# A change to a kernel

A Trainium2 kernel in raw Bass. Each change is traced through the code before it is run; then its result is given, and at the end why.

## The inputs

The reference program's inputs, by name, type and shape:

~~~text
x: float32 [8, 256, 128]
cond_64: float32 [8, 64]
mask_BxS_bf1: bool [8, 256]
L0_cond_g_norm: float32 [128]
L0_cond_Wq: float32 [128, 1024]
L0_cond_Wkv: float32 [128, 128]
L0_cond_q_scale: float32 [64]
L0_cond_k_scale: float32 [64]
L0_cond_null_attn_bias: float32 [16]
L0_cond_w0: float32 [1, 128]
L0_cond_b0: float32 [128]
L0_cond_g0: float32 [128]
L0_cond_w1: float32 [128, 128]
L0_cond_b1: float32 [128]
L0_cond_g1: float32 [128]
L0_cond_w2: float32 [128, 16]
L0_cond_b2: float32 [16]
L0_cond_Wout: float32 [1024, 128]
L0_cond_g_out: float32 [128]
L0_ffn_clip_x: float32 [1]
L0_ffn_clip_down: float32 [1]
L0_ffn_w_gate: float32 [352, 128]
L0_ffn_w_up: float32 [352, 128]
L0_ffn_w_down: float32 [128, 352]
~~~

## The kernel

This version passes the check below. Parts that the changes do not touch are left out, as marked.

~~~python
from contextlib import ExitStack
import concourse.bass as bass
from concourse import mybir
F32 = mybir.dt.float32
F32R = mybir.dt.float32r
BF16 = mybir.dt.bfloat16
I8 = mybir.dt.int8
I32 = mybir.dt.int32
U8 = mybir.dt.uint8
U16 = mybir.dt.uint16
ALU = mybir.AluOpType
ACT = mybir.ActivationFunctionType
AX = mybir.AxisListType
P = 128
B, N, C = 8, 256, 128
H, D = 16, 64
HP = H // 2
I = 352
# ... lines 19 to 24 left out
NEG = -1.0e38
KEYS1 = N + 2
# ... lines 27 to 30 left out
GB = 4
# ... lines 32 to 34 left out
        self.at = at
# ... lines 36 to 42 left out
        self.made = c + 1 if 4 <= c + 1 < GB * B else None
# ... lines 44 to 52 left out
def heads(at):
    b, h = at // GB, at % GB * GH
    return [(b * H + h + i, b % 2, h + i) for i in range(GH)]
# ... lines 56 to 58 left out
LOOP = GB * B - 2
def over_groups(group):
    for at in range(LOOP):
        group(Group(at))
def build(nc, x, cond, mask, g_norm, Wq, Wkv, q_scale, k_scale, null_bias, w0, b0, g0, w1, b1, g1, w2, b2,
          Wout, g_out, clip_x, clip_down, w_gate, w_up, w_down, out):
    table_dram = nc.dram_tensor("relative_table", [H, TABW], F32, kind="Internal")
    with ExitStack() as ctx:
        def sb(name, shape, dt=F32):
            return ctx.enter_context(nc.sbuf_tensor(name, shape, dt))
        def sem(name):
            return ctx.enter_context(nc.semaphore(name))
        prob = sb("prob", [P, 2, H, KEYS])
        early = prob[:, 1, :, :].rearrange("p h k -> p (h k)")
        wq = early[:, 0:H * D]
        xT0 = early[:, H * D + 4 * C:H * D + 4 * C + N]
        hidn = early[:, H * D:H * D + 2 * C].rearrange("p (t c) -> p t c", t=2)
        late = prob[:, 0, :, :].rearrange("p h k -> p (h k)")
        wrow = late[:, 0:3 * IT * P].rearrange("p (k t c) -> p k t c", k=3, t=IT)
        ident = sb("ident", [P, P])
        identb = sb("identb", [P, P], BF16)
        neghalf = sb("neghalf", [P, 16])
        X = sb("X", [P, 2 * B, C])
        gcol = sb("gcol", [P, 1])
        wqh = sb("wqh", [P, H * D], F32R)
        wql = sb("wql", [P, H * D], F32R)
        wkv = sb("wkv", [P, 2 * D])
# ... lines 86 to 100 stand in the diff
        vcol = sb("vcol", [P, 1])
        vnull = sb("vnull", [P, HP, 2 * H])
        unull = sb("unull", [P, 2, C])
        sel = sb("sel", [P, 2])
        mask_u = sb("mask_u", [1, B * N], U8)
        mask_min = sb("mask_min", [1, 1], I32)
        mrow = sb("mrow", [1, B, KEYS1 + KEYS0], BF16)
        ones_row = sb("ones_row", [1, P], BF16)
        bias = sb("bias", [P, H, BW])
        w1s = sb("w1s", [P, C])
        w2s = sb("w2s", [P, H])
        b2c = sb("b2c", [H, 1])
        hidT = sb("hidT", [P, N])
        table = sb("table", [H, TABW])
# ... lines 115 to 143 left out
        qn = sb("qn", [P, 8, D])
        qT = [sb(f"qT{i}", [P, HP, N]) for i in range(2)]
        score = sb("score", [P, 4, KEYS])
        negmax = sb("negmax", [P, 2, H, 2])
        rowsum = sb("rowsum", [P, 2, H, 2])
        rrow = sb("rrow", [P, 2, H, 2])
        pT = sb("pT", [P, 4, 3 * P])
        pTe = sb("pTe", [P, 4, 3 * P])
        oT = sb("oT", [P, 2, HP, N])
        pnT = sb("pnT", [P, P])
        ost = sb("ost", [P, 2, 6])
        omv = sb("omv", [P, 2, 2])
        ors = sb("ors", [P, 2])
# ... lines 157 to 162 stand in the diff
        asc = sb("asc", [P, 2])
        ainv = sb("ainv", [P, 2])
        spare_o = oT[:, :, :, :].rearrange("p a k n -> p (a k n)")
        words = B * N // 4
# ... lines 167 to 172 left out
        table_load = sb("table_load", [P, 3])
# ... lines 174 to 184 left out
        bank = [two[:, i, :] for two in (front, back) for i in range(2)]
        bank += [psum(f"bank{i}", 1)[:, 0, :] for i in range(4, 8)]
        score_ps = bank[0:4]
        val_ps, q_ps, qT_ps, misc = bank[4:8]
        front_tails, back_tails = front[:, :, 3 * P:4 * P], back[:, :, 3 * P:4 * P]
        def halves(ps):
            return ps[:, 0:N].rearrange("p (t c) -> p t c", t=2)
        def y_turned(m):
            return front_tails if m < B - 2 else halves(qT_ps)
        def null_out(m):
            return (bank[3][:, 3 * P:4 * P] if m < B - 1 else qT_ps[:, 0:P])[0:2 * H, :]
        def y_out(t):
            return misc[:, t * P:t * P + P]
        gate_ps, up_ps, down_ps = bank[0:3], bank[3:6], bank[6:8]
# ... lines 199 to 205 stand in the diff
        table_pad, table_out, stored = sem("table_pad"), sem("table_out"), sem("stored")
# ... lines 207 to 213 stand in the diff
        mask_ready = sem("mask_ready")
        mlp_made, mlp_stat, mlp_aggr, mlp_eps, mlp_rstd, mlp_norm, mlp_t, mlp_a = (sem(n) for n in (
            "mlp_made", "mlp_stat", "mlp_aggr", "mlp_eps", "mlp_rstd", "mlp_norm", "mlp_t", "mlp_a"))
        table_ready = sem("table_ready")
        null_v, null_a = sem("null_v"), sem("null_a")
        null_column, null_zero = sem("null_column"), sem("null_zero")
        w_v, w_t, w_a = sem("w_v"), sem("w_t"), sem("w_a")
        ffn_w = sem("ffn_w")
        x_stat, x_aggr, x_eps, x_rstd, x_norm = (sem(n) for n in ("x_stat", "x_aggr", "x_eps", "x_rstd", "x_norm"))
        xT_done, xT_ready, xT_low, kv_done, kv_ready = (sem(n) for n in (
            "xT_done", "xT_ready", "xT_low", "kv_done", "kv_ready"))
        w_pad, unull_done, unull_ready, vnull_ready, sig_exp = (sem(n) for n in (
            "w_pad", "unull_done", "unull_ready", "vnull_ready", "sig_exp"))
        wq_high, wq_low, ld_w1 = sem("wq_high"), sem("wq_low"), sem("ld_w1")
        k_n2, k_clamp, k_rk, kz_ready, kT_done, kT_ready = (sem(n) for n in (
            "k_n2", "k_clamp", "k_rk", "kz_ready", "kT_done", "kT_ready"))
        q_done, q_sq, q_n2, q_clamp, q_rq, q_norm, qT_done, qT_ready = (sem(n) for n in (
            "q_done", "q_sq", "q_n2", "q_clamp", "q_rq", "q_norm", "qT_done", "qT_ready"))
        s_done, scored, exped, inverted, normed = (sem(n) for n in (
            "s_done", "scored", "exped", "inverted", "normed"))
        pT_done, pT_ready, o_done, oT_ready = (sem(n) for n in ("pT_done", "pT_ready", "o_done", "oT_ready"))
        pTe_ready = sem("pTe_ready")
        n_done, n_ready, y_done, y_stat, y_aggr, y_eps, y_rstd, y_norm, yT_done, yT_ready, y_max = (sem(n) for n in (
            "n_done", "n_ready", "y_done", "y_stat", "y_aggr", "y_eps", "y_rstd", "y_norm", "yT_done", "yT_ready",
            "y_max"))
        f_v, spread, xq_ready, gu_done, gate_ready, h_ready, hmax_ready, hq_ready, down_done = (
            sem(n) for n in ("f_v", "spread", "xq_ready", "gu_done", "gate_ready", "h_ready", "hmax_ready",
                             "hq_ready", "down_done"))
# ... lines 242 to 248 stand in the diff
        x_dram = x.rearrange("b (t p) c -> p (b t) c", p=P)
        out_dram = out.rearrange("b (t p) c -> p (b t) c", p=P)
        def row(v):
# ... lines 252 to 254 left out
        def line(v):
            return v.rearrange("(a c) -> a c", a=1)
        block = ctx.enter_context(nc.Block())
        @block.sync
        def _(sp):
            sp.dma_start(X[:, 0:2, :], x_dram[:, 0:2, :]).then_inc(ld_x0, 16)
            for dst, src in ((gcol[:, :], col(g_norm)), (wkv[:, :], Wkv)):
                sp.dma_start(dst, src).then_inc(ld_kv, 16)
            sp.dma_start(mask_u[:, :], mask.rearrange("(a b) n -> a (b n)", a=1)).then_inc(ld_mask, 16)
            sp.dma_start(wq[:, :], Wq).then_inc(ld_wq, 16)
            for dst, src in ((qs_row, line(q_scale)), (ks_row, line(k_scale)), (cond_row, line(cond[0])),
                             (null_row, line(null_bias))):
                sp.dma_start(dst, src).then_inc(ld_keys, 16)
            for dst, src in ((w2s[:, :], w2), (b2c[:, :], col(b2))):
                sp.dma_start(dst, src).then_inc(ld_w2, 16)
# ... lines 270 to 282 left out
            for dst, src in ((gout[:, :], col(g_out)),
                             (clips[:, 0:1], row(clip_x)), (clips[:, 1:2], row(clip_down))):
                sp.dma_start(dst, src).then_inc(ld_misc, 16)
            sp.wait_ge(w_pad, 2)
            for dst, src in ((wrow[:, 0, 0:IT - 1, :], w_gate[0:(IT - 1) * P, :].rearrange("(t p) c -> p t c", p=P)),
# ... lines 288 to 291 left out
                sp.dma_start(dst, src).then_inc(ld_ffn, 16)
# ... lines 293 to 300 left out
        def _(pool):
            pool.memset(ident[:, :], 0.0).then_inc(consts, 1)
            pool.memset(neghalf[:, :], -0.5).then_inc(consts, 1)
            pool.iota(pos_i[:, :], pattern=[[1, N]], base=0, channel_multiplier=0).then_inc(iota_done, 1)
# ... lines 305 to 312 stand in the diff
            pool.memset(vnull[:, :, :], 0.0).then_inc(consts, 1)
            pool.memset(unull[:, :, :], 0.0).then_inc(null_zero, 1)
            pool.memset(pnT[:, :], 0.0).then_inc(null_zero, 1)
            def power(src, dst, n, width, before, clamped, done, eps):
                before()
                if eps:
                    pool.tensor_scalar(src, src, EPS, 1.0, ALU.add, ALU.mult).then_inc(clamped, 1)
                else:
                    pool.tensor_scalar(src, src, 1e-24, None, ALU.max).then_inc(clamped, 1)
                pool.wait_ge(clamped, n + 1)
                pool.tensor_tensor(dst, src, neghalf[:, 0:width], ALU.pow).then_inc(done, 1)
            def x_power(n):
                power(mv[:, :, 1], rstd[:, :], n, 2, lambda: held(pool, x_aggr, 2 * (n + 1), pool_passed),
                      x_eps, x_rstd, True)
# ... lines 327 to 332 left out
            def y_power(m):
                power(omv[:, :, 1], ors[:, :], m, 2, lambda: held(pool, y_aggr, 2 * (m + 1), pool_passed),
                      y_eps, y_rstd, True)
# ... lines 336 to 343 stand in the diff
            power(kn2[:, :], rk[:, :], 0, 3, lambda: held(pool, k_n2, 2, pool_passed), k_clamp, k_rk, False)
            q_power(1, 1)
            pool.wait_ge(keys_ready, 1)
            pool.tensor_copy(bias[:, :, 0:1], nb.unsqueeze(2)).then_inc(null_column, 1)
            q_power(2, 2)
            x_power(1)
            q_power(3, 3)
            def normalise(pair):
                held(pool, inverted, pair[0][0] // 2 + 1, pool_passed)
                for _, par, h in pair:
                    for t, cols in ((1, slice(0, KEYS1)), (0, slice(KEYS1, KEYS1 + KEYS0))):
                        pool.tensor_scalar(prob[:, par, h, cols], prob[:, par, h, cols], rrow[:, par, h, t:t + 1],
                                           1.0, ALU.mult, ALU.mult).then_inc(normed, 1)
            def group(s):
                if s.turned is not None:
                    normalise(heads(s.turned)[2:4])
                if s.at == 2:
                    x_power(2)
                if s.g == 1 and s.prev is not None:
                    y_power(s.prev)
                if s.made is not None:
                    q_power(s.made, s.made % 4)
                if s.g == 3 and s.b + 3 < B:
# ... lines 367 to 377 stand in the diff
                    normalise(heads(at)[0:2])
                    normalise(heads(at)[2:4] if at == LOOP else heads(at)[2:3])
                y_power(B - 1)
            over_groups(group)
            ending()
            pool.wait_ge(f_v, 2)
            pool.tensor_scalar(sgu[:, :, :], wsc[:, 0:2, :], asc[:, 0:1], 1.0, ALU.mult, ALU.mult).then_inc(sgu_ready, 1)
            for k in range(4):
                pool.wait_ge(last_ready, 2 * (k + 1))
                pool.tensor_tensor(hT[:, IT - 1, 512 * k:512 * k + 512], last_gate[:, k % 2, :], last_up[:, k % 2, :],
                                   ALU.mult).then_inc(last_done, 1)
            pool.wait_ge(scaled, 2)
# ... lines 390 to 401 stand in the diff
                    act.wait_ge(xT_low, n - 1)
                act.copy(halves(xTh[n % 2]), ps).then_inc(xT_ready, 1)
                act.copy(halves(xTr), ps[:, ::-1, ::-1]).then_inc(xT_ready, 1)
            def kv_evac(n, ps):
                act.wait_ge(kv_done, n + 1)
                act.copy(kv[:, :, :], ps).then_inc(kv_ready, 1)
            def v_copy(n):
                if n > 1:
                    act.wait_ge(o_done, GB * (n - 1))
                act.wait_ge(kv_ready, n + 1)
                act.copy(val[n % 2][:, :, :], kv[:, :, D:2 * D]).then_inc(v_ready, 1)
            def kT_evac(n, ps):
                act.wait_ge(kT_done, n + 1)
                act.copy(kT[n % 2][:, :].rearrange("p (b k) -> p b k", b=2)[:, :, 1:P + 1], ps).then_inc(kT_ready, 1)
            def yT_evac(m):
                act.wait_ge(yT_done, m + 1)
                if m == B - 1:
                    act.wait_ge(raw_max, 1)
                act.activation(halves(yT[:, m * N:m * N + N]), y_turned(m), ACT.Copy,
                               scale=gout[:, 0:1]).then_inc(yT_ready, 1)
            def q_square(c, ps):
                act.wait_ge(q_done, c + 1)
                act.wait_ge(q_n2, c) if c > 0 else None
# ... lines 425 to 457 stand in the diff
            mask_v = mask_u[:, :].rearrange("p (b n) -> p b n", b=B)[:, :, ::-1].rearrange("p b (t k) -> p b t k", t=2)
            act.activation(keys1, mask_v, ACT.Copy, scale=-NEG, bias=NEG).then_inc(mask_ready, 1)
            act.wait_ge(ld_v, 16 * 2)
            act.wait_ge(consts, 6)
            for a in range(2):
                for t in range(2):
                    dst = vnull[a * D:a * D + D, :, :].rearrange("p k h -> p (k h)")[:, 2 * a + t::2 * H + 4]
                    act.copy(dst, vcol[a * D:a * D + D, 0:1].broadcast_to([D, HP])).then_inc(vnull_ready, 1)
            def exponent(head):
                g, par, h = head
                for t, cols in ((1, slice(0, KEYS1)), (0, slice(KEYS1, KEYS1 + KEYS0))):
# ... lines 469 to 472 left out
            def pT_evac(at, i):
# ... lines 474 to 477 left out
                act.copy(pT[:, h % 4, :], bank[i][:, 0:3 * P]).then_inc(pT_ready, 1)
# ... lines 479 to 485 left out
            def group(s):
# ... lines 487 to 513 left out
                if s.first and s.g == 1:
# ... lines 515 to 517 left out
                    for t in range(2):
                        act.activation(unull[0:2 * H, t, :], misc[0:2 * H, 0:C], ACT.Copy,
                                       scale=sel[0:2 * H, t:t + 1]).then_inc(unull_ready, 1)
# ... lines 521 to 548 left out
            for k in range(4):
                for f in range(IT):
# ... lines 551 to 554 left out
                    if f < IT - 1:
                        if n > 1:
                            act.wait_ge(h_ready, n - 1)
                        act.activation(gate[:, n % 2, :], gate_ps[f][:, :], ACT.Silu,
                                       scale=sgu[:, 0, f:f + 1]).then_inc(gate_ready, 1)
                    else:
                        if k > 1:
                            act.wait_ge(last_done, k - 1)
                        if k < 2:
                            cols = slice(512 * (k + 2), 512 * (k + 2) + 512)
                            act.wait_ge(x8, k + 3)
                            act.copy(xqb[:, cols], xq[:, cols]).then_inc(xq_ready, 1)
                        act.activation(last_gate[:, k % 2, :], gate_ps[f][:, :], ACT.Silu,
                                       scale=sgu[:, 0, f:f + 1]).then_inc(last_ready, 1)
                        act.activation(last_up[:, k % 2, :], up_ps[f][:, :], ACT.Copy,
                                       scale=sgu[:, 1, f:f + 1]).then_inc(last_ready, 1)
# ... lines 571 to 575 left out
        def _(pe):
            def xT_make(n, t, ps):
                if t == 0:
                    pe.wait_ge(x_norm, 2 * (n + 1))
                product = pe.transpose(ps[:, t, :], xn[:, t, :], ident[:, :])
                if t == 1:
                    product.then_inc(xT_done, 1)
# ... lines 583 to 602 left out
            def q_make(c, q, par, ps):
                pe.wait_ge(q_norm, c)
                for xx, ww in ((xTh, wqh), (xTh, wql), (xTl, wqh)):
                    last = pe.matmul(ps[:, :], xx[par][:, P * (q % 2):P * (q % 2) + P],
                                     ww[:, 512 * (q // 2):512 * (q // 2) + 512], start=xx is xTh and ww is wqh,
                                     stop=xx is xTl)
                last.then_inc(q_done, 1)
            def q_make_first(q):
                if q == 3:
                    pe.wait_ge(q_norm, 1)
                pe.matmul(q_ps0[q][:, :], xT0[:, P * (q % 2):P * (q % 2) + P],
                          wq[:, 512 * (q // 2):512 * (q // 2) + 512], start=True, stop=True).then_inc(q_done, 1)
            def qT_make(c):
# ... lines 616 to 618 left out
                for k in range(4):
                    head_pair = qn[:, 2 * k:2 * k + 2, :].rearrange("p a d -> p (a d)")
                    last = pe.transpose(qT_ps[:, k * P:k * P + P], head_pair, ident[:, :])
                last.then_inc(qT_done, 1)
            def keep_busy(count, ps):
                for _ in range(count):
                    pe.transpose(ps[:, 0:P], ident[:, :], ident[:, :])
            def mlp_turn(layer):
                pe.wait_ge(mlp_norm, 2 * (layer + 1))
                for t in range(2):
                    last = pe.transpose(bank[0][:, t * P:t * P + P], hidn[:, t, :], ident[:, :])
# ... lines 630 to 659 stand in the diff
            q_make_first(0)
            pe.wait_ge(wkv_ready, 1)
            for t in range(2):
                kv_make(0, t, halves(misc))
# ... lines 664 to 669 stand in the diff
            pe.wait_ge(ld_w2, 16 * 2)
            pe.wait_ge(mlp_a, 2)
            pe.matmul(bank[1][0:H, 0:N], w2s[:, :], hidT[:, :], start=True, stop=True).then_inc(mlp_made, 1)
# ... lines 673 to 675 left out
            keep_busy(4, idle)
            pe.wait_ge(kv_ready, 1)
            pe.wait_ge(kz_ready, 1)
            pe.transpose(misc[:, 2 * P:3 * P], kz[:, 2, :], ident[:, :])
            for t in range(2):
                kT_make(0, t, halves(misc))
# ... lines 682 to 688 left out
            def w_turn(k):
# ... lines 690 to 695 left out
                for t in range(IT):
                    last = pe.matmul(score_ps[k % 2][:, t * P:t * P + P], wintb[:, k, t, :], identb[:, :],
# ... lines 698 to 703 left out
            def null_output():
# ... lines 705 to 707 left out
                for k in range(HP):
                    last = pe.matmul(misc[0:2 * H, 0:C], vnull[:, k, :], wout[:, k, :], start=k == 0,
# ... lines 710 to 727 left out
            def y_null(m):
                pe.wait_ge(n_ready, m + 1)
                for t in range(2):
                    pe.matmul(y_out(t), pnT[:, :], unull[:, t, :], start=False, stop=True,
                              skip_group_check=True).then_inc(y_done, 1)
            def scores(s, pair, masked):
# ... lines 734 to 743 left out
                for t, at, c0 in ((1, 0, 0), (0, KEYS1, P + 1)):
                    for a in range(2):
                        rows = slice(a * D, a * D + D)
# ... lines 747 to 751 left out
            def values(at):
                m, g = at // GB, at % GB
                if g == 0:
                    pe.wait_ge(v_ready, m + 1)
                last_group = at == GB * B - 1
                turned = pTe if at == LOOP else pT
                ps = q_ps if last_group else val_ps
                if at > 0 and not last_group:
                    pe.wait_ge(oT_ready, at)
                for pair in range(2):
                    if at == LOOP:
                        pe.wait_ge(pTe_ready, 2 * pair + 2)
                    else:
                        pe.wait_ge(pT_ready, GH * (at - 1 if at > LOOP else at) + 2 * pair + 2)
                    for blk, c0, c1, i0 in ((1, 0, N, 0), (0, N, N + P, P)):
                        for a in range(2):
                            last = pe.matmul(ps[a * D:a * D + D, pair * N + i0:pair * N + N], val[m % 2][:, blk, :],
                                             turned[:, 2 * pair + a, c0:c1], start=blk == 1, stop=blk == 0,
                                             skip_group_check=True)
                last.then_inc(o_done, 1)
# ... lines 772 to 789 left out
            def turn(s, i):
                g, par, h = heads(s.turned)[i]
                if s.live:
                    pe.wait_ge(scored, 2 * (heads(s.at)[i][0] + 1))
                else:
                    pe.wait_ge(pTe_ready, i + 1)
                if g == H * B - 1:
                    pe.wait_ge(last_normed, 2)
                else:
                    pe.wait_ge(normed, 2 * g + 2)
                if i < 2:
                    low_make(s, i)
                if i == 3 and s.null is not None and s.live:
                    null_weights(s.null)
                for k, c0 in enumerate((KEYS1 + 1, P + 2, 1)):
                    product = pe.transpose(bank[i][:, k * P:k * P + P], prob[:, par, h, c0:c0 + P], ident[:, :])
                product.then_inc(pT_done, 1)
# ... lines 807 to 820 left out
            def ending(masked):
# ... lines 822 to 830 left out
                turn(s, 2)
                turn(s, 3)
# ... lines 833 to 836 left out
                turn(s, 0)
                turn(s, 1)
                values(LOOP - 1)
                turn(s, 2)
                turn(s, 3)
# ... lines 842 to 852 stand in the diff
                        y_products(at, pair)
                y_null(s.null)
                for k in range(3):
                    w_turn(k)
                down_scale_turn()
                keep_busy(8, q_ps)
            def group(s, masked):
                if s.at == 2:
                    first_scores(s, masked)
                    values(s.summed)
# ... lines 863 to 870 left out
                if s.at == 0:
                    for t in range(2):
                        xT_make(1, t, halves(misc))
# ... lines 874 to 879 left out
                    y_null(s.prev)
                if s.made is not None:
                    if s.made % 4 == 0:
# ... lines 883 to 888 stand in the diff
                    turn(s, 1)
                if s.quarter is not None:
                    qT_make(s.quarter)
                if s.turned is not None:
                    turn(s, 2)
                    turn(s, 3)
            def over_partitions(k):
                pe.wait_ge(f_v, 1 + 3 * k)
                pe.transpose(misc[:, 0:P], amax[:, k:k + 1].broadcast_to([P, P]), ident[:, :]).then_inc(spread, 1)
            def ffn():
# ... lines 899 to 916 left out
                for k in range(3):
# ... lines 918 to 920 left out
                    for j in range(4):
                        i0 = (4 * k + j) * P
                        for f in range(IT):
                            last = pe.matmul(down_ps[k % 2][:, j * P:j * P + P], hqb[:, f, i0:i0 + P], wT[:, 2, f, :],
# ... lines 925 to 944 left out
        def _(dve):
            def x_stats(n):
                for t in range(2):
                    dve.bn_stats(stat[:, t, :], X[:, 2 * n + t, :]).then_inc(x_stat, 1)
                held(dve, x_stat, 2 * (n + 1), dve_passed)
                for t in range(2):
                    dve.bn_aggr(mv[:, t, :], stat[:, t, :]).then_inc(x_aggr, 1)
            def x_normalise(n):
                dve.wait_ge(x_rstd, n + 1)
                dve.wait_ge(x_aggr, 2 * (n + 1))
                for t in range(2):
                    dve.tensor_scalar(xn[:, t, :], X[:, 2 * n + t, :], mv[:, t, 0:1], rstd[:, t:t + 1],
                                      ALU.subtract, ALU.mult).then_inc(x_norm, 1)
# ... lines 958 to 966 left out
            def k_scale_out(src, t):
                dst = kz[:, t, :].rearrange("p (a r) -> p a r", r=D)
                return dve.scalar_tensor_tensor(dst, src.unsqueeze(1).broadcast_to([P, 2, D]), rk[:, t:t + 1],
                                                qks.unsqueeze(1).broadcast_to([P, 2, D]), ALU.mult, ALU.mult)
            def k_normalise(n):
                dve.wait_ge(k_rk, n + 1)
                for t in range(2):
                    last = k_scale_out(kv[:, t, 0:D], t)
                last.then_inc(kz_ready, 1)
            def q_norm2(c, q):
                dve.wait_ge(q_sq, c + 1)
                dve.tensor_reduce(qn2[:, q, :], sq[:, :, :], AX.X, ALU.add).then_inc(q_n2, 1)
            def q_normalise(c, q, ps):
# ... lines 980 to 982 left out
                dve.tensor_tensor(qn[:, :, :], ps[:, :].rearrange("p (h d) -> p h d", d=D),
                                  rq[:, q, :].unsqueeze(2).broadcast_to([P, 8, D]), ALU.mult).then_inc(q_norm, 1)
            def qT_evac(c, q, par):
                dve.wait_ge(qT_done, c + 1)
                dve.tensor_copy(qT[par][:, 4 * (q // 2):4 * (q // 2) + 4, P * (q % 2):P * (q % 2) + P],
                                qT_ps[:, :].rearrange("p (k i) -> p k i", k=4)).then_inc(qT_ready, 1)
            def mlp_stats(layer):
                dve.wait_ge(mlp_made, layer + 1)
                for t in range(2):
                    dve.bn_stats(mst[:, t, :], hid_ps[:, t, :]).then_inc(mlp_stat, 1)
                held(dve, mlp_stat, 2 * (layer + 1), dve_passed)
                for t in range(2):
                    dve.bn_aggr(mmv[:, t, :], mst[:, t, :]).then_inc(mlp_aggr, 1)
            def mlp_normalise(layer):
                dve.wait_ge(mlp_rstd, layer + 1)
                dve.wait_ge(mlp_aggr, 2 * (layer + 1))
# ... lines 999 to 1022 stand in the diff
            dve.wait_ge(keys_ready, 1)
            dve.tensor_tensor_reduce(ksq[:, 2, :], condk, condk, 1.0, 0.0, ALU.mult, ALU.add,
                                     kn2[:, 2:3]).then_inc(null_v, 1)
            q_norm2(1, 1)
            dve.wait_ge(mlp_made, 3)
            dve.wait_ge(ld_w2, 16 * 2)
            dve.tensor_scalar(table[:, P - 1:TABW], bank[1][0:H, 0:N], b2c[:, 0:1], None,
                              ALU.add).then_inc(table_ready, 1)
            q_normalise(0, 0, q_ps0[0])
# ... lines 1032 to 1037 stand in the diff
            dve.wait_ge(ld_x, 16)
            x_stats(1)
# ... lines 1040 to 1052 stand in the diff
                    dve.wait_ge(ld_ffn, 16 * 5)
                    dve.tensor_reduce(wmax[:, 0:2, :], wrow[:, 0:2, :, :], AX.X, ALU.max,
                                      apply_absolute_value=True).then_inc(w_v, 1)
                if h == 1:
                    dve.tensor_reduce(wmax[:, 2, 0:1], wrow[:, 2, :, :].rearrange("p t c -> p (t c)"), AX.X, ALU.max,
                                      apply_absolute_value=True).then_inc(w_v, 1)
                    dve.wait_ge(w_v, 2)
                    dve.tensor_copy(wmax[:, 2, 1:IT], wmax[:, 2, 0:1].broadcast_to([P, IT - 1])).then_inc(ffn_w, 1)
                    dve.wait_ge(ffn_w, 1)
                    dve.tensor_scalar(wsc[:, :, :], wmax[:, :, :], 1.0 / QMAX, 1e-30, ALU.mult,
# ... lines 1063 to 1065 left out
                if h in (2, 3, 4):
                    k = h - 2
                    dve.wait_ge(ffn_w, 3)
                    dve.tensor_tensor(wint[:, k, :, :], wrow[:, k, :, :],
                                      winv[:, k, :].unsqueeze(2).broadcast_to([P, IT, P]), ALU.mult).then_inc(ffn_w, 1)
# ... lines 1071 to 1100 left out
            def y_normalise(m):
                dve.wait_ge(y_rstd, m + 1)
                for t in range(2):
                    dve.tensor_scalar(yn[:, t, :], y_out(t), omv[:, t, 0:1], ors[:, t:t + 1],
                                      ALU.subtract, ALU.mult).then_inc(y_norm, 1)
            def yT_absmax(m):
                dve.wait_ge(yT_ready, m + 1)
                dve.tensor_reduce(ymax[:, m:m + 1], yT[:, m * N:m * N + N], AX.X, ALU.max,
                                  apply_absolute_value=True).then_inc(y_max, 1)
# ... lines 1110 to 1114 left out
            def last_normalise():
                _, par, h = heads(GB * B - 1)[3]
                dve.wait_ge(inverted, 2 * GB * B)
                for t, cols in ((1, slice(0, KEYS1)), (0, slice(KEYS1, KEYS1 + KEYS0))):
                    dve.tensor_scalar(prob[:, par, h, cols], prob[:, par, h, cols], rrow[:, par, h, t:t + 1],
                                      None, ALU.mult).then_inc(last_normed, 1)
            def group(s):
                if s.g == 2 and s.prev is not None:
                    y_normalise(s.prev)
# ... lines 1124 to 1130 left out
                if s.first:
                    dve.wait_ge(ld_bias[s.g], 16 * 2)
                score_pair(heads(s.at)[0:2])
                if s.turned is not None:
# ... lines 1135 to 1145 stand in the diff
                    q_norm2(s.made, s.made % 4)
                if s.quarter > 2:
                    qT_evac(s.quarter, s.quarter % 4, s.quarter // 4 % 2)
                if s.at == 1:
                    x_stats(2)
                if s.at == 2:
                    x_normalise(2)
                if s.at == GB:
# ... lines 1154 to 1158 left out
                if s.g == 0 and s.prev is not None and s.b + 2 < B:
                    x_normalise(s.b + 2)
# ... lines 1161 to 1163 left out
                    xT_split_low(s.b + 2, s.b % 2)
                if s.g == 2 and s.b + 3 < B:
                    x_stats(s.b + 3)
            def pTe_copy(i):
# ... lines 1168 to 1177 stand in the diff
                score_pair(heads(LOOP + 1)[0:2])
                invert(heads(LOOP)[2:4])
                score_pair(heads(LOOP + 1)[2:4])
                pTe_copy(0)
                pTe_copy(1)
                invert(heads(LOOP + 1)[0:2])
                oT_copy(LOOP - 1)
                pTe_copy(2)
                pTe_copy(3)
                invert(heads(LOOP + 1)[2:4])
                last_normalise()
# ... lines 1189 to 1194 stand in the diff
                ffn_weights(3)
# ... lines 1196 to 1209 stand in the diff
                dve.tensor_reduce(gmax[:, k:k + 1], misc[:, 0:P], AX.X, ALU.max).then_inc(g_max, 1)
                dve.wait_ge(g_max, k + 1)
                dve.scalar_tensor_tensor(asc[:, k:k + 1], sig[:, k:k + 1], 1.0 / QMAX, gmax[:, k:k + 1], ALU.mult,
                                         ALU.mult).then_inc(f_v, 1)
                dve.wait_ge(f_v, 2 + 3 * k)
                dve.reciprocal(ainv[:, k:k + 1], asc[:, k:k + 1]).then_inc(f_v, 1)
                dve.wait_ge(f_v, 3 + 3 * k)
            def h_absmax(k, f):
                if f == IT - 1:
                    dve.wait_ge(last_done, k + 1)
                else:
                    dve.wait_ge(h_ready, k * (IT - 1) + f + 1)
# ... lines 1222 to 1228 stand in the diff
                if k == 3:
                    dve.wait_ge(yT_ready, B)
                dve.tensor_scalar(xq[:, cols], yT[:, cols], ainv[:, 0:1], None, ALU.mult).then_inc(x8, 1)
                if k < 2:
                    dve.wait_ge(x8, k + 1)
                    dve.tensor_copy(xqb[:, cols], xq[:, cols]).then_inc(xq_ready, 1)
            dve.wait_ge(sgu_ready, 1)
            for k in range(4):
                for f in range(IT - 1):
                    n = k * (IT - 1) + f
                    dve.wait_ge(gate_ready, n + 1)
                    dve.scalar_tensor_tensor(hT[:, f, 512 * k:512 * k + 512], up_ps[f][:, :], sgu[:, 1, f:f + 1],
                                             gate[:, n % 2, :], ALU.mult, ALU.mult).then_inc(h_ready, 1)
# ... lines 1242 to 1248 left out
            dve.tensor_reduce(amax[:, 1:2], hmax[:, :], AX.X, ALU.max).then_inc(f_v, 1)
            scales(1)
            def h_quantise(k):
                for f in range(IT):
                    cols = slice(512 * k, 512 * k + 512)
# ... lines 1254 to 1299 left out
~~~

## The check

Each version is built for the chip and then run in the instruction-level simulator with its race detector on. The run must end, and the outputs must be finite and agree with the reference within bounds. A version can fail by a data race, a semaphore race, a deadlock, NaN or inf, wrong values, a read of memory that it has not written, or a refusal by the build. The simulator fills memory that was never written with NaN and refuses most reads of bytes that still belong to an earlier tile. The race detector takes semaphore waits and drains, with what follows from them, as order. Queue order serves between TensorE's matmuls and transposes, except in the row-tile case below; on another engine it does not order a compute instruction's write after an earlier compute instruction's read, whatever the distance. It also counts as data races, when nothing orders them, two engines on one PSUM bank and 32-partition quadrant, reads included; two matmuls from different row tiles of one tiling mode into one bank and quadrant; and two Pool instructions in which different Q7 cores both read or both write the same 16 partitions, the cores being counted from each operand's start partition. A wait on an engine's compute instruction covers its earlier compute instructions. Most reads of SBUF or PSUM bytes last written under another tensor's name are refused, padding included.

## Change 1, to the kernel above

~~~diff
--- before.py
+++ after.py
@@ -86,15 +86,14 @@
         wout = sb("wout", [P, HP, C])
         gout = sb("gout", [P, 1])
         at = H * D + 4 * C + N
-        rows, at = early[0:1, at:at + 3 * C + 4 * D + H], at + 3 * C + 4 * D + H
+        rows, at = early[:, at:at + C], at + C
+        factors, at = early[:, at:at + C], at + C
+        pos, at = early[:, at:at + N], at + N
+        pos_i, at = early[0:1, at:at + N].bitcast(I32), at + N
         ones, at = early[0:1, at:at + P], at + P
-        wb0, at = early[0:2, at:at + C], at + C
-        pos, at = early[0:2, at:at + N], at + N
-        pos_i = early[0:1, at:at + N].bitcast(I32)
-        g0_row, g1_row, b1_row = (rows[0:1, C * i:C * i + C] for i in range(3))
-        qs_row, ks_row, qks_row, cond_row = (rows[0:1, 3 * C + D * i:3 * C + D * i + D] for i in range(4))
-        null_row = rows[0:1, 3 * C + 4 * D:3 * C + 4 * D + H]
-        key_rows = rows[0:1, 3 * C + 2 * D:3 * C + 4 * D + H]
+        scales_row = early[0:1, at:at + 4 * D + H]
+        qs_row, ks_row, qks_row, cond_row = (scales_row[:, D * i:D * i + D] for i in range(4))
+        null_row, key_rows = scales_row[:, 4 * D:4 * D + H], scales_row[:, 2 * D:4 * D + H]
         spread_keys = sb("spread_keys", [P, 2 * D + H])
         qks, condk, nb = spread_keys[:, 0:D], spread_keys[:, D:2 * D], spread_keys[:, 2 * D:2 * D + H]
         gcols = sb("gcols", [P, 2])
@@ -157,6 +156,7 @@
         yn = sb("yn", [P, 2, C])
         yT = sb("yT", [P, B * N])
         ymax = sb("ymax", [P, B])
+        gabs = sb("gabs", [P, 1])
         yraw = sb("yraw", [P, 1])
         amax = sb("amax", [P, 2])
         gmax = sb("gmax", [P, 2])
@@ -199,7 +199,7 @@
         last_down_ps = bank[2:6]
         q_ps0 = [bank[i] for i in (5, 2, 4, 5)]
         hid_ps = bank[1][:, 0:N].rearrange("p (t c) -> p t c", t=2)
-        gcols_ps, keys_ps = qT_ps[:, 0:2], qT_ps[:, P:P + 2 * D + H]
+        gcols_ps, keys_ps = qT_ps[:, 0:P], qT_ps[:, P:P + 2 * D + H]
         ld_x0, ld_x, ld_kv, ld_wq, ld_keys, ld_mlp0, ld_g, ld_b1, ld_w2, ld_mask, ld_misc, ld_wout, ld_ffn = (
             sem(n) for n in ("ld_x0", "ld_x", "ld_kv", "ld_wq", "ld_keys", "ld_mlp0", "ld_g", "ld_b1", "ld_w2",
                              "ld_mask", "ld_misc", "ld_wout", "ld_ffn"))
@@ -207,7 +207,8 @@
         ld_v, sel_ready, min_ready = sem("ld_v"), sem("sel_ready"), sem("min_ready")
         ld_bias = [sem(f"ld_bias{k}") for k in range(4)]
         consts = sem("consts")
-        iota_done, pos_ready = sem("iota_done"), sem("pos_ready")
+        iota_done, pos_ready, rows_zero, ones_done = (sem(n) for n in (
+            "iota_done", "pos_ready", "rows_zero", "ones_done"))
         wkv_ready, qks_ready = sem("wkv_ready"), sem("qks_ready")
         gcols_done, gcols_ready, keys_done, keys_ready = (sem(n) for n in (
             "gcols_done", "gcols_ready", "keys_done", "keys_ready"))
@@ -242,7 +243,7 @@
         res_ready = [sem(f"res_ready{k}") for k in range(3)]
         res_last, sig_ready, last_normed = sem("res_last"), sem("sig_ready"), sem("last_normed")
         g_max, sgu_ready, raw_max = sem("g_max"), sem("sgu_ready"), sem("raw_max")
-        ident_b = sem("ident_b")
+        ident_b, gabs_ready = sem("ident_b"), sem("gabs_ready")
         dve_passed, pool_passed = sem("dve_passed"), sem("pool_passed")
         x8, h8, last_ready, last_done, scaled, v_ready = (sem(n) for n in (
             "x8", "h8", "last_ready", "last_done", "scaled", "v_ready"))
@@ -305,8 +306,7 @@
             pool.wait_ge(consts, 2)
             pool.affine_select(out=ident[:, :], in_=ident[:, :], compare_op=ALU.not_equal, fill=1.0, base=0,
                                pattern=[[-1, P]], channel_multiplier=1).then_inc(consts, 1)
-            pool.memset(pos[:, :], 1.0).then_inc(iota_done, 1)
-            pool.memset(ones[:, :], 1.0).then_inc(iota_done, 1)
+            pool.memset(ones[:, :], 1.0).then_inc(ones_done, 1)
             pool.memset(bias[:, :, P + 1:P + 2], NEG).then_inc(consts, 1)
             pool.memset(table[:, 0:P - 1], NEG).then_inc(table_pad, 1)
             pool.memset(mrow[:, :, 0:KEYS1 + 1:P + 1], 0.0).then_inc(consts, 1)
@@ -336,8 +336,8 @@
             def mlp_power(layer):
                 power(mmv[:, :, 1], mrs[:, :], layer, 2, lambda: held(pool, mlp_aggr, 2 * (layer + 1), pool_passed),
                       mlp_eps, mlp_rstd, True)
+            x_power(0)
             mlp_power(0)
-            x_power(0)
             mlp_power(1)
             q_power(0, 0)
             pool.wait_ge(null_v, 1)
@@ -367,11 +367,11 @@
                     x_power(s.b + 3)
                 if s.kv is not None:
                     k_power(s.kv)
-                normalise(heads(s.at)[0:2])
-                if s.b == B - 1 and s.g == 1:
+                if s.b == B - 1 and s.g == 0:
                     pool.wait_ge(n_done, s.b)
                     pool.memset(wrow[:, 0:2, IT - 1, :], 0.0).then_inc(w_pad, 1)
                     pool.memset(wrow[:, 2, IT - 1, IL:P], 0.0).then_inc(w_pad, 1)
+                normalise(heads(s.at)[0:2])
             def ending():
                 normalise(heads(LOOP - 1)[2:4])
                 for at in (LOOP, LOOP + 1):
@@ -390,12 +390,14 @@
             pool.tensor_tensor(res[:, 4:8, :], res[:, 4:8, :], X[:, 4:8, :], ALU.add).then_inc(res_ready[1], 1)
         @block.scalar
         def _(act):
-            for dst, src in ((wb0[0:1, :], line(w0[0])), (wb0[1:2, :], line(b0))):
-                act.dma_start(dst, src).then_inc(ld_mlp0, 16)
-            for dst, src in ((g0_row, line(g0)), (g1_row, line(g1))):
-                act.dma_start(dst, src).then_inc(ld_g, 16)
+            act.wait_ge(rows_zero, 1)
+            for i, src in enumerate((w0[0], b0)):
+                act.dma_start(rows[i:i + 1, :], line(src)).then_inc(ld_mlp0, 16)
+            act.wait_ge(rows_zero, 2)
+            for i, src in enumerate((g0, g1)):
+                act.dma_start(factors[i:i + 1, :], line(src)).then_inc(ld_g, 16)
+            act.dma_start(factors[2:3, :], line(b1)).then_inc(ld_b1, 16)
             act.dma_start(w1s[:, :], w1).then_inc(ld_w1, 16)
-            act.dma_start(b1_row, line(b1)).then_inc(ld_b1, 16)
             def xT_evac(n, ps):
                 act.wait_ge(xT_done, n + 1)
                 if n > 1:
@@ -425,33 +427,35 @@
                 act.activation(sq[:, :, :], ps[:, :].rearrange("p (h d) -> p h d", d=D), ACT.Square).then_inc(q_sq, 1)
             def mlp_silu(layer):
                 act.wait_ge(mlp_t, layer + 1)
-                act.activation(hidT[:, :], bank[0][:, 0:N], ACT.Silu, scale=gcols[:, layer:layer + 1]).then_inc(mlp_a, 1)
+                act.activation(hidT[:, :], bank[0][:, 0:N], ACT.Silu,
+                               scale=gcols[:, layer:layer + 1]).then_inc(mlp_a, 1)
             act.wait_ge(consts, 2)
             act.activation(table_load[:, 0:1], neghalf[:, 0:1], ACT.Silu)
             act.wait_ge(gcols_done, 1)
-            act.copy(gcols[:, :], gcols_ps).then_inc(gcols_ready, 1)
+            act.copy(gcols[:, :], gcols_ps[:, 0:2]).then_inc(gcols_ready, 1)
             act.wait_ge(gcols_ready, 1)
-            mlp_silu(0)
             act.wait_ge(xT_done, 1)
             act.wait_ge(ld_kv, 16 * 2)
             act.activation(xT0[:, :], misc[:, 0:N], ACT.Copy, scale=gcol[:, 0:1]).then_inc(xT_ready, 1)
             act.copy(xTr[:, :], misc[:, 0:N][:, ::-1]).then_inc(xT_ready, 1)
+            mlp_silu(0)
+            act.wait_ge(ld_wq, 16)
+            act.activation(wqh[:, 0:512], wq[:, 0:512], ACT.Copy, scale=gcol[:, 0:1]).then_inc(wq_high, 1)
             q_square(0, q_ps0[0])
             kv_evac(0, halves(misc))
             act.wait_ge(keys_done, 1)
             act.copy(spread_keys[:, :], keys_ps).then_inc(keys_ready, 1)
             q_square(1, q_ps0[1])
             mlp_silu(1)
+            act.activation(table_load[:, 1:2], neghalf[:, 0:1], ACT.Exp)
             q_square(2, q_ps0[2])
-            act.activation(table_load[:, 1:2], neghalf[:, 0:1], ACT.Exp)
+            act.activation(wqh[:, 512:1024], wq[:, 512:1024], ACT.Copy, scale=gcol[:, 0:1]).then_inc(wq_high, 1)
             act.wait_ge(kT_done, 1)
             for par in range(2):
                 act.copy(kT[par][:, 0:KEYS1:P + 1], misc[:, 2 * P:2 * P + 2]).then_inc(null_a, 1)
             kT_evac(0, halves(misc))
             v_copy(0)
             q_square(3, q_ps0[3])
-            act.wait_ge(ld_wq, 16)
-            act.activation(wqh[:, :], wq[:, :], ACT.Copy, scale=gcol[:, 0:1]).then_inc(wq_high, 1)
             act.wait_ge(ld_mask, 16)
             act.wait_ge(consts, 5)
             keys1 = mrow[0:1, :, 0:KEYS1].rearrange("p b (t k) -> p b t k", t=2)[:, :, :, 1:P + 1]
@@ -630,30 +634,28 @@
                 last.then_inc(mlp_t, 1)
             idle = bank[3]
             pe.wait_ge(consts, 3)
-            keep_busy(8, idle)
+            keep_busy(6, idle)
             pe.wait_ge(pos_ready, 1)
-            pe.wait_ge(iota_done, 3)
             pe.wait_ge(ld_mlp0, 16 * 2)
             for t in range(2):
-                last = pe.matmul(hid_ps[:, t, :], pos[:, t * P:t * P + P], wb0[:, :], start=True, stop=True)
+                last = pe.matmul(hid_ps[:, t, :], pos[:, t * P:t * P + P], rows[:, :], start=True, stop=True)
             last.then_inc(mlp_made, 1)
-            keep_busy(4, idle)
             pe.wait_ge(ld_g, 16 * 2)
-            for layer, g_row in enumerate((g0_row, g1_row)):
-                last = pe.matmul(gcols_ps[:, layer:layer + 1], g_row, ones[0:1, 0:1], start=True, stop=True)
-            last.then_inc(gcols_done, 1)
-            keep_busy(8, idle)
+            pe.wait_ge(ld_b1, 16)
+            pe.transpose(gcols_ps, factors[:, :], ident[:, :]).then_inc(gcols_done, 1)
+            keep_busy(6, idle)
+            for t in range(2):
+                xT_make(0, t, halves(misc))
+            keep_busy(3, idle)
             mlp_turn(0)
             keep_busy(3, idle)
-            for t in range(2):
-                xT_make(0, t, halves(misc))
             pe.wait_ge(ld_w1, 16)
-            pe.wait_ge(ld_b1, 16)
             pe.wait_ge(mlp_a, 1)
             for t in range(2):
-                pe.matmul(hid_ps[:, t, :], hidT[:, t * P:t * P + P], w1s[:, :], start=True, stop=False,
+                pe.matmul(hid_ps[:, t, :], ident[:, 2:3].broadcast_to([P, P]), factors[:, :], start=True, stop=False,
                           skip_group_check=True)
-                last = pe.matmul(hid_ps[:, t, :], ones[:, :], b1_row, start=False, stop=True, skip_group_check=True)
+                last = pe.matmul(hid_ps[:, t, :], hidT[:, t * P:t * P + P], w1s[:, :], start=False, stop=True,
+                                 skip_group_check=True)
             last.then_inc(mlp_made, 1)
             pe.wait_ge(xT_ready, 1)
             pe.wait_ge(ld_wq, 16)
@@ -664,6 +666,7 @@
             q_make_first(1)
             pe.wait_ge(ld_keys, 16 * 4)
             pe.wait_ge(qks_ready, 1)
+            pe.wait_ge(ones_done, 1)
             pe.matmul(keys_ps, ones[:, :], key_rows, start=True, stop=True).then_inc(keys_done, 1)
             mlp_turn(1)
             keep_busy(3, idle)
@@ -842,11 +845,13 @@
                 for pair in range(2):
                     y_products(LOOP - 1, pair)
                 s = Group(GB * B)
-                for i in range(4):
-                    turn(s, i)
+                turn(s, 0)
+                turn(s, 1)
+                values(LOOP)
+                turn(s, 2)
+                turn(s, 3)
                 pe.wait_ge(yT_ready, B - 1)
                 null_weights(s.null)
-                values(LOOP)
                 values(LOOP + 1)
                 for at in (LOOP, LOOP + 1):
                     for pair in range(2):
@@ -883,6 +888,8 @@
                         if s.first:
                             pe.wait_ge(wq_low, 1)
                         pe.wait_ge(xT_low, s.next)
+                    if s.made == GB + 2:
+                        pe.wait_ge(wq_low, 2)
                     q_make(s.made, s.made % 4, s.made // 4 % 2, q_ps)
                 if s.turned is not None:
                     turn(s, 0)
@@ -999,24 +1006,39 @@
                 for t in range(2):
                     dve.tensor_scalar(hidn[:, t, :], hid_ps[:, t, :], mmv[:, t, 0:1], mrs[:, t:t + 1],
                                       ALU.subtract, ALU.mult).then_inc(mlp_norm, 1)
-            dve.wait_ge(iota_done, 2)
-            dve.tensor_copy(pos[0:1, :], pos_i[:, :]).then_inc(pos_ready, 1)
+            def split_low(half):
+                cols = slice(512 * half, 512 * half + 512)
+                dve.wait_ge(wq_high, half + 1)
+                dve.scalar_tensor_tensor(wql[:, cols], wq[:, cols], gcol[:, 0:1], wqh[:, cols].bitcast(F32), ALU.mult,
+                                         ALU.subtract).then_inc(wq_low, 1)
+            def mask_tail():
+                mask_v = mask_u[:, :].rearrange("p (b n) -> p b n", b=B)
+                dve.tensor_scalar(mrow[0:1, :, KEYS1 + 1:KEYS1 + P + 1], mask_v[:, :, ::-1][:, :, P:N], 1.0, -NEG,
+                                  ALU.subtract, ALU.mult).then_inc(mask_ready, 1)
+            dve.memset(rows[:, :], 0.0).then_inc(rows_zero, 1)
+            dve.memset(factors[:, :], 0.0).then_inc(rows_zero, 1)
+            dve.memset(pos[:, :], 0.0).then_inc(rows_zero, 1)
+            dve.wait_ge(rows_zero, 3)
+            dve.memset(pos[0:2, :], 1.0).then_inc(rows_zero, 1)
+            dve.wait_ge(rows_zero, 4)
+            dve.wait_ge(iota_done, 1)
+            dve.tensor_copy(pos[0:1, :], pos_i).then_inc(pos_ready, 1)
+            dve.wait_ge(ld_x0, 16)
+            x_stats(0)
+            mlp_stats(0)
+            x_normalise(0)
+            dve.wait_ge(ld_kv, 16 * 2)
+            dve.tensor_scalar(wkv[:, :], wkv[:, :], gcol[:, 0:1], None, ALU.mult).then_inc(wkv_ready, 1)
+            mlp_normalise(0)
             dve.memset(ones_row[0:1, :], 1.0).then_inc(mask_ready, 1)
             dve.wait_ge(consts, 3)
             dve.tensor_reduce(sel[:, ::-1], ident[:, 0:2 * H].rearrange("p (h t) -> p t h", t=2), AX.X,
                               ALU.add).then_inc(sel_ready, 1)
-            mlp_stats(0)
-            dve.wait_ge(ld_x0, 16)
-            x_stats(0)
-            mlp_normalise(0)
-            dve.wait_ge(ld_kv, 16 * 2)
-            dve.tensor_scalar(wkv[:, :], wkv[:, :], gcol[:, 0:1], None, ALU.mult).then_inc(wkv_ready, 1)
-            x_normalise(0)
             dve.wait_ge(ld_mask, 16)
             dve.tensor_reduce(mask_min[:, :], mask_u[:, :].bitcast(U16), AX.X, ALU.min).then_inc(min_ready, 1)
-            mlp_stats(1)
             dve.wait_ge(ld_keys, 16 * 4)
             dve.scalar_tensor_tensor(qks_row, qs_row, SCALE, ks_row, ALU.mult, ALU.mult).then_inc(qks_ready, 1)
+            mlp_stats(1)
             q_norm2(0, 0)
             mlp_normalise(1)
             k_norm2(0)
@@ -1032,6 +1054,7 @@
             dve.wait_ge(k_rk, 1)
             k_scale_out(condk, 2)
             k_normalise(0)
+            mask_tail()
             q_norm2(2, 2)
             qT_evac(0, 0, 0)
             q_normalise(1, 1, q_ps0[1])
@@ -1040,13 +1063,6 @@
             qT_evac(1, 1, 0)
             q_norm2(3, 3)
             q_normalise(2, 2, q_ps0[2])
-            x_normalise(1)
-            dve.wait_ge(wq_high, 1)
-            dve.scalar_tensor_tensor(wql[:, :], wq[:, :], gcol[:, 0:1], wqh[:, :].bitcast(F32), ALU.mult,
-                                     ALU.subtract).then_inc(wq_low, 1)
-            mask_v = mask_u[:, :].rearrange("p (b n) -> p b n", b=B)
-            dve.tensor_scalar(mrow[0:1, :, KEYS1 + 1:KEYS1 + P + 1], mask_v[:, :, ::-1][:, :, P:N], 1.0, -NEG,
-                              ALU.subtract, ALU.mult).then_inc(mask_ready, 1)
             def ffn_weights(h):
                 if h == 0:
                     dve.tensor_copy(identb[:, :], ident[:, :]).then_inc(ident_b, 1)
@@ -1135,11 +1151,15 @@
                     invert(heads(s.turned)[2:4])
                 if s.kz is not None and s.first:
                     k_normalise(s.kz)
+                if s.at == 0:
+                    x_normalise(1)
                 score_pair(heads(s.at)[2:4])
                 if s.at == 0:
                     qT_evac(2, 2, 0)
                     q_normalise(3, 3, q_ps0[3])
                 invert(heads(s.at)[0:2])
+                if s.at < 2:
+                    split_low(s.at)
                 if s.g == 1 and s.prev is not None:
                     y_stats(s.prev)
                 if s.made is not None:
@@ -1168,10 +1188,10 @@
                 dve.wait_ge(pT_done, heads(LOOP)[i][0] + 1)
                 dve.tensor_copy(pTe[:, i, :], bank[i][:, 0:3 * P]).then_inc(pTe_ready, 1)
             def ending():
+                y_normalise(B - 2)
                 score_pair(heads(LOOP)[0:2])
                 invert(heads(LOOP - 1)[2:4])
                 score_pair(heads(LOOP)[2:4])
-                y_normalise(B - 2)
                 oT_copy(LOOP - 2)
                 invert(heads(LOOP)[0:2])
                 ffn_weights(0)
@@ -1189,6 +1209,8 @@
                 yT_absmax(B - 3)
                 ffn_weights(1)
                 clip_scales()
+                dve.wait_ge(ld_misc, 16 * 3)
+                dve.scalar_tensor_tensor(gabs[:, :], gout[:, :], -1.0, gout[:, :], ALU.mult, ALU.max).then_inc(gabs_ready, 1)
                 oT_copy(LOOP)
                 ffn_weights(2)
                 oT_copy(LOOP + 1)
@@ -1196,14 +1218,13 @@
                 ffn_weights(4)
                 y_stats(B - 1)
                 yT_absmax(B - 2)
+                dve.wait_ge(y_max, B - 1)
+                dve.tensor_reduce(ymax[:, B - 1:B], ymax[:, 0:B - 1], AX.X, ALU.max).then_inc(y_max, 1)
                 y_normalise(B - 1)
             over_groups(group)
             ending()
             dve.wait_ge(yT_done, B)
             dve.tensor_reduce(yraw[:, :], qT_ps[:, 0:N], AX.X, ALU.max, apply_absolute_value=True).then_inc(raw_max, 1)
-            dve.wait_ge(raw_max, 1)
-            dve.wait_ge(ld_misc, 16 * 3)
-            dve.tensor_scalar(ymax[:, B - 1:B], yraw[:, :], gout[:, 0:1], None, ALU.mult).then_inc(y_max, 1)
             def scales(k):
                 dve.wait_ge(sig_ready, 2)
                 dve.wait_ge(spread, k + 1)
@@ -1222,7 +1243,10 @@
                 dve.tensor_reduce(hmax[:, k * IT + f:k * IT + f + 1], hT[:, f, 512 * k:512 * k + 512], AX.X, ALU.max,
                                   apply_absolute_value=True).then_inc(hmax_ready, 1)
             dve.wait_ge(y_max, B)
-            dve.tensor_reduce(amax[:, 0:1], ymax[:, :], AX.X, ALU.max, apply_absolute_value=True).then_inc(f_v, 1)
+            dve.wait_ge(raw_max, 1)
+            dve.wait_ge(gabs_ready, 1)
+            dve.scalar_tensor_tensor(amax[:, 0:1], yraw[:, :], gabs[:, 0:1], ymax[:, B - 1:B], ALU.mult,
+                                     ALU.max).then_inc(f_v, 1)
             scales(0)
             for k in range(4):
                 cols = slice(512 * k, 512 * k + 512)
~~~

### Trace

1. Hunks in order.
- `early` is re-laid: `rows`, `factors`, `pos` on 128 partitions, `pos_i`, `ones`, `scales_row` on one.
- `gabs` is added. `gcols_ps` becomes [P, P] in `qT_ps`. Semaphores `rows_zero`, `ones_done` and `gabs_ready` are added.
- Pool: the `pos` memset is gone, `ones` counts on `ones_done`, `x_power(0)` precedes `mlp_power(0)`, and the `w_pad` memsets move to g == 0, before `normalise`.
- ACT: its DMAs wait on `rows_zero`, `mlp_silu(0)` moves, and `wqh` is made in halves.
- PE: new first-layer, factor and b1 products; `values(LOOP)` sits between turns; `wq_low` 2 is awaited at made 6.
- DVE: setup memsets and new order, `mask_tail`, `split_low` and `x_normalise(1)` in groups, `y_normalise(B - 2)` earlier, and a new amax path.

2. Layout. `at` starts at 1024+512+256 = 1792. `rows` 1792-1920, `factors` to 2048, `pos` to 2304, `pos_i` to 2560, `ones` to 2688, `scales_row` (256+16) to 2960. `early` has 16*KEYS columns with KEYS above 258, so at least 4128. `hidn` is 1024-1280 and `xT0` 1536-1792. Nothing printed overlaps. `gabs` adds 4 data bytes per partition.

3. Is every byte of the full-height operands written? DVE zeroes `rows`, `factors` and `pos` (`rows_zero` 1, 2, 3), waits for 3, writes ones into `pos[0:2]` (4), waits for 4 and `iota_done` 1, then copies `pos_i` into `pos[0:1]`. ACT's DMAs into rows 0 and 1 wait on `rows_zero` 1, those into `factors` on 2. All increments come from one engine, so each threshold has one meaning. PE waits on `pos_ready` 1, after all four memsets, and on `ld_mlp0` 32, `ld_g` 32 and `ld_b1` 16. No NaN reaches the array.

4. Values. First layer: pos[0]*w0 + pos[1]*b0, other rows zero; right. `transpose(factors)` puts g0 in column 0 and g1 in column 1, and ACT copies `[:, 0:2]`. b1: stationary `ident[:, 2:3]` broadcast picks row 2 of `factors`, which is b1. It starts the group and the `hidT` product adds with start=False. The t=1 start clears bits across the bank, but the t=0 pair has finished; by the Trainium skill's PSUM page only bits are cleared, so t=0 data stands.

5. Does PE overwrite `hid_ps` while DVE reads it? `mlp_turn(0)` waits on `mlp_norm` 2, so the reads are over. `keys_ps` shares `qT_ps` with `gcols_ps`: ACT's copy of the factors precedes `mlp_silu(0)`, whose `mlp_a` 1 PE awaits earlier. `ones` is covered by the new `ones_done` wait; its two former users are removed.

6. Setup as a cycle: DVE stats of x need `ld_x0`; `mlp_stats(0)` needs `mlp_made` 1, which needs only `consts` 3, loads and `pos_ready`. Pool does `x_power(0)`, then `mlp_power(0)`; DVE produces `x_aggr` first, matching. PE: `xT_make(0)` (x_norm 2), then `mlp_turn(0)`. ACT: `gcols_done`, `xT_done` 1, then `mlp_t` 1, the same order. Then `mlp_a` 1 releases PE's second layer, `q_done` 1 releases `q_square(0)`, and DVE's `q_norm2(0, 0)` follows `mlp_stats(1)`. No cycle.

7. `mask_tail` reads `mask_u`, already gated by DVE's `ld_mask` wait, and writes columns 259 to 386. Pool's zeros are columns 0, 129, 258 and ACT's part ends before 258; all disjoint. `mask_ready` still totals 3. PE's threshold is left out; the total is unchanged.

8. `split_low(0)` in group 0: could PE's `q_make(4)` wait on `wq_low` 1 while DVE waits on PE? Ahead of it DVE has both score pairs, `x_normalise(1)`, `qT_evac(2)`, `q_normalise(3)` and `invert(heads[0:2])`. But `q_make` opens with `pe.wait_ge(q_norm, c)`; for c=4 that already needs `q_normalise(3)`, hence both pairs and `qT_evac(2)`. That leaves the invert and the split, and the invert needs ACT's exponents of heads 0 and 1. ACT's order in the group is left out; an ACT wait on `q_done` 5 before those exponents would close a cycle, but none is printed.

9. `x_normalise(1)` now lies after the first score pair. PE's `xT_make(1)` at group 0 needs `x_norm` 4; it stands after the omitted lines where scores begin. Pool's `x_power(1)` comes before `q_power(3, 3)` and needs only `x_stats(1)`, still in setup. Old `xn` readers finished long before, through the q chain.

10. Halves. made 4 and 5 use columns 0-511 (`q // 2` = 0), covered by `wq_low` 1. made 6 and 7 use the second half, covered by `wq_low` 2, which DVE gives at group 1. Each `wq_low` follows a wait on its `wq_high`. `wq` lies in `prob[:, 1]`, first overwritten by exponents of batch 1 at group 4; these follow `scored` of that group, a later DVE instruction than `split_low(1)`, and DVE awaited ACT's reads of `wq` too.

11. `w_pad` at group 28: Pool waits for `n_done` 7 before normalising group 28. `Group(GB*B)` has g=0 and supplies `s.null`, so null_weights(6) belongs to group 28, inside `turn(s, 3)`. That turn needs `normed` of group 27, done at the top of Pool's group 28, and `scored` of group 28, which needs DVE and ACT, not `normed` of group 28. The q made then is 31: PE makes it before the turns, and Pool's `q_power` of it stands before the wait for `n_done`. PE gets there. The bytes are the first 1152 columns of `prob[:, 0]` at most: heads 0-2 of batch 6, whose last reader is that null product, covered by `n_done`. SP still waits for `w_pad` 2.

12. PE ending: `values(LOOP)` needs `pTe_ready` 4 and `oT_ready` 30. DVE does `oT_copy(LOOP - 1)` and `pTe_copy(2)`, `(3)` without waiting for turns of group 31. `turn(s, 2)` needs `pTe_ready` 3, already met. `values` uses `val_ps`, the turns use `bank[i]`. Earlier `y_normalise(B - 2)` needs Pool's `y_power(6)` from group 29, fed by `y_stats(6)` in the same group; it closes.

13. Amax. Before the new reduce, `y_max` counts m = 0..6, so the wait for 7 is exact; it writes `ymax[:, 7]` and makes 8. `gabs` = max(-g, g). amax = max(yraw*|g|, max of others), yraw being an absolute maximum: equal to the former value. Waits on `y_max` 8, `raw_max` 1 and `gabs_ready` 1 cover the operands, all in SBUF, and `f_v` still gains one.

14. Forecast: no fault follows from the printed lines. The riskiest new wait is `wq_low` 1 against DVE's later `split_low(0)`; the existing `q_norm` wait in `q_make` closes most of it, leaving only ACT's unprinted order. The riskiest new read is the full-height `factors`, closed by `rows_zero` with `pos_ready`. The version is expected to pass, with a deadlock in group 0 the main residual.

Verdict before the run: it passes the check (chance of passing: 80 in 100).

### Result

The version passed the check. It also gave the right result on a Trainium2 chip.

## Why change 1 passed

A near version failed with a data race:

~~~text
RaceCondition: Single-core race (core 0)
READ(prob) without proper synchronization with prior op WRITE(prob) that updates ld_g to 16, but this READ only waited on ld_g >= 0. The prior op is SDMA packets on HWDGE queue of Activation (qActDynamicHW) engines 0 (#2 on engine 0).
Prior Instruction I-808 : ACT DMACopy out=[dt.float32@prob_set+43072:[[16512, 1], [1, 128]]] in=[dt.float32@in_L0_cond_g0_dram_set:[[128, 1], [1, 128]]] queue=qActDynamicHW mode=Copy oob_is_err=True cce_op=AluOpType.bypass single_packet=False ant_dge_precooked=True  update:S[ld_g]+=16
[cut]
~~~

From that version to this one (the hunks that bear on the fault; 2 others are left out):

~~~diff
--- before.py
+++ after.py
@@ -88,4 +88,5 @@
         at = H * D + 4 * C + N
         rows, at = early[:, at:at + C], at + C
+        factors, at = early[:, at:at + C], at + C
         pos, at = early[:, at:at + N], at + N
         pos_i, at = early[0:1, at:at + N].bitcast(I32), at + N
@@ -393,7 +394,8 @@
             for i, src in enumerate((w0[0], b0)):
                 act.dma_start(rows[i:i + 1, :], line(src)).then_inc(ld_mlp0, 16)
+            act.wait_ge(rows_zero, 2)
             for i, src in enumerate((g0, g1)):
-                act.dma_start(rows[2 + i:3 + i, :], line(src)).then_inc(ld_g, 16)
-            act.dma_start(rows[4:5, :], line(b1)).then_inc(ld_b1, 16)
+                act.dma_start(factors[i:i + 1, :], line(src)).then_inc(ld_g, 16)
+            act.dma_start(factors[2:3, :], line(b1)).then_inc(ld_b1, 16)
             act.dma_start(w1s[:, :], w1).then_inc(ld_w1, 16)
             def xT_evac(n, ps):
@@ -641,5 +643,5 @@
             pe.wait_ge(ld_g, 16 * 2)
             pe.wait_ge(ld_b1, 16)
-            pe.transpose(gcols_ps, rows[:, :], ident[:, :]).then_inc(gcols_done, 1)
+            pe.transpose(gcols_ps, factors[:, :], ident[:, :]).then_inc(gcols_done, 1)
             keep_busy(6, idle)
             for t in range(2):
@@ -651,5 +653,5 @@
             pe.wait_ge(mlp_a, 1)
             for t in range(2):
-                pe.matmul(hid_ps[:, t, :], ident[:, 4:5].broadcast_to([P, P]), rows[:, :], start=True, stop=False,
+                pe.matmul(hid_ps[:, t, :], ident[:, 2:3].broadcast_to([P, P]), factors[:, :], start=True, stop=False,
                           skip_group_check=True)
                 last = pe.matmul(hid_ps[:, t, :], hidT[:, t * P:t * P + P], w1s[:, :], start=False, stop=True,
@@ -1015,8 +1017,9 @@
                                   ALU.subtract, ALU.mult).then_inc(mask_ready, 1)
             dve.memset(rows[:, :], 0.0).then_inc(rows_zero, 1)
+            dve.memset(factors[:, :], 0.0).then_inc(rows_zero, 1)
             dve.memset(pos[:, :], 0.0).then_inc(rows_zero, 1)
-            dve.wait_ge(rows_zero, 2)
+            dve.wait_ge(rows_zero, 3)
             dve.memset(pos[0:2, :], 1.0).then_inc(rows_zero, 1)
-            dve.wait_ge(rows_zero, 3)
+            dve.wait_ge(rows_zero, 4)
             dve.wait_ge(iota_done, 1)
             dve.tensor_copy(pos[0:1, :], pos_i).then_inc(pos_ready, 1)
~~~

The place where it could break is the first-layer product, which now reads `rows[:, :]` on all 128 partitions. PE starts it after `pos_ready` 1 and `ld_mlp0` 32. The waits on `ld_g` and `ld_b1` come later.

It holds because only w0 and b0 are loaded into `rows`. The line `factors, at = early[:, at:at + C], at + C` gives g0, g1 and b1 other bytes. `factors` is read only after `ld_g` 32 and `ld_b1` 16.

The near version loaded g0 through `rows[2 + i:3 + i, :]`. The message's write at 43072 is 2 x 16512 + 10048, and 10048 is 8256 (half of 16512) + 1792. That is partition 2 of `rows`. The read that "only waited on ld_g >= 0" is likely the first-layer product; the message does not name it.

The rule comes from the message and the stated check: a load's write must be ordered before any read of those bytes by semaphore waits or drains, or by what follows from them, even if zeros of `pos` multiply them. The DMA skill page likewise makes the completion semaphore the only order. Whether the near version gives wrong numbers on a chip was not run.

The trace in hindsight. The forecast was right. Step 3 decided it, by listing the loads into `rows` and `factors` with their waits. It pooled `ld_mlp0`, `ld_g` and `ld_b1` into one list, and did not say that the first-layer read precedes the last two and is safe only because `rows` takes no such load. Step 14 credits `factors` to `rows_zero` with `pos_ready`. That covers the zeroing; `ld_g` 32 and `ld_b1` 16 cover the loads. Steps 8, 9 and 11 rested partly on left-out lines (ACT's order, PE's lines ahead of `xT_make(1)`, the `Group` fields). The result settles them: no deadlock in group 0, and the early `w_pad` memsets are ordered.

To carry over. When a matmul operand is widened to all partitions of a shared staging tile, list every DMA that writes any partition of it, and check that the first full-height read is ordered against each one by semaphore waits or drains, or by what follows from them, even where zeros in the other operand cancel the values.
